# A change to a kernel

A Trainium2 kernel in Tile for eight cores. Each change is traced through the code before it is run; then its result is given, and at the end why.

## The inputs

From the reference program:

~~~python
kernel_name = 'mk_metaformer_d1_conv_nchw256_007682'
~~~

The reference program's inputs, by name, type and shape, before any split over the cores:

~~~text
x: bfloat16 [4, 256, 64, 64]
L0_conv_weight: bfloat16 [256, 256, 3, 3]
L0_conv_bias: bfloat16 [256]
L0_conv_offset_w: bfloat16 [18, 256, 3, 3]
L0_conv_offset_b: bfloat16 [18]
L0_ffn_router_w: bfloat16 [8, 256]
L0_ffn_w1: bfloat16 [8, 256, 256]
L0_ffn_b1: bfloat16 [8, 256]
L0_ffn_w2: bfloat16 [8, 256, 256]
L0_ffn_b2: bfloat16 [8, 256]
~~~

## The kernel

This version passes the check below.

~~~python
import numpy as np
import ml_dtypes
import concourse.bass as bass
import concourse.tile as tile
from concourse import mybir
from contextlib import ExitStack
F32 = mybir.dt.float32
F16 = mybir.dt.float16
BF16 = mybir.dt.bfloat16
U16 = mybir.dt.uint16
U32 = mybir.dt.uint32
I32 = mybir.dt.int32
ALU = mybir.AluOpType
ACTF = mybir.ActivationFunctionType
NT = 4
R = 8
WP = 72
E = 8
REACH = 3.0
SP = ()
C = 192
PAD = 512
M = 18 * 576
def input_shard_spec():
    return {"x": (("core_a", "core_b"), None, None, None)}
def V(ap, dims, off=0):
    return bass.AP(ap.tensor, ap.offset + off, [list(ap.ap[0])] + [list(d) for d in dims])
class K:
    def __init__(self, tc, ins, outs, es):
        self.tc, self.nc, self.ins, self.out, self.es = tc, tc.nc, ins, outs[0], es
    def constants(self):
        nc = self.nc
        tab = np.zeros((4, 32, 16, 2, 8), np.float32)
        m, r2, p8 = np.arange(16)[:, None, None], np.arange(2)[None, :, None], np.arange(8)[None, None, :]
        for g in range(4):
            for k in range(9):
                tab[g, k] = (2 * g + r2) + k // 3 - 1 - (m - 4) + 0 * p8
                tab[g, 9 + k] = p8 + 8 * (m % 2) - 4 - m // 2 + k % 3 - 1 + 0 * r2
        cen = (np.eye(256, dtype=np.float32) - 1.0 / 256).reshape(2, 128, 256).transpose(1, 0, 2)
        mk = np.zeros((128, 3), np.float32)
        mk[:, 1] = 1.0
        self.tab_d = nc.inline_tensor(tab.reshape(128, 256).astype(np.float16), "tab")
        self.cen_d = nc.inline_tensor(np.ascontiguousarray(cen).reshape(128, 512).astype(ml_dtypes.bfloat16), "cen")
        self.id16_d = nc.inline_tensor(np.eye(128, dtype=np.float16), "id16")
        self.idb_d = nc.inline_tensor(np.eye(128).astype(ml_dtypes.bfloat16), "idb")
        self.iota_d = nc.inline_tensor(np.tile(np.arange(8, dtype=np.float32), (128, 1)), "iota8")
        p, q = np.arange(128)[:, None], np.arange(128)[None, :]
        g16 = np.concatenate([p < q, np.ones((128, 128)), p % 16 == q % 16, np.tile(q % 16, (128, 1)),
                              np.tile(np.arange(96), (128, 1)), 2 * (p // 16 == np.arange(8))], 1)
        self.g16_d = nc.inline_tensor(g16.astype(np.float16), "g16")
        g32 = np.concatenate([2 * (p + 128 * np.arange(4)), np.tile(C * np.arange(8), (128, 1))], 1)
        self.g32_d = nc.inline_tensor(g32.astype(np.float32), "g32")
        i = np.arange(36)
        base = np.stack([8 * (i // 9) + (i % 9) // 3 - 1, i % 3 - 1], 1).reshape(72)
        tok = np.arange(512)
        rc = np.concatenate([tok // 64, tok % 64])
        p = np.arange(128)[:, None]
        src = np.concatenate([2 * np.arange(32)[None, :] + p // 64, p % 64], 1)
        far = np.concatenate([np.tile(base, (128, 1)), np.tile(rc, (128, 1)), src], 1)
        self.far_d = nc.inline_tensor(far.astype(np.float32), "far")
        self.top_d = nc.inline_tensor(np.tile(np.array([[0, 32]], np.float32), (128, 1)), "top")
        self.mask_d = nc.inline_tensor(mk, "hmask")
    def pools(self):
        tc, es = self.tc, self.es
        self.cst = es.enter_context(tc.sbuf_pool(name="cst", bufs=1))
        self.wk = es.enter_context(tc.sbuf_pool(name="wk", bufs=2))
        self.sp = es.enter_context(tc.sbuf_pool(name="sp", bufs=4))
        self.ps = es.enter_context(tc.psum_pool(name="ps", bufs=1))
        self.pacc = es.enter_context(tc.psum_pool(name="pacc", bufs=1))
        self.dr = es.enter_context(tc.tile_pool(name="dr", bufs=1, space=bass.MemoryType.DRAM))
    def loads(self, early):
        nc, ins, cst = self.nc, self.ins, self.cst
        pid = nc.sync.partition_id()
        half = nc.sync.snap(pid % 2)
        x = ins["x"]
        self.xr = xr = cst.tile([128, 2, 40, 64], BF16, name="xr")
        xv = x.rearrange("b (a p) h w -> p (b a) h w", p=128)
        for lo, n in ((0, 12), (12, 20)):
            nc.sync.dma_start(out=V(xr[:], [[2560, 2], [1, n * 64]], (4 + lo) * 64),
                              in_=xv[:, :, bass.ds(half * 32 + lo, n), :].rearrange("p a r w -> p a (r w)"))
        self.hm = cst.tile([128, 2], F32, name="hm")
        nc.sync.dma_start(out=self.hm[:], in_=self.mask_d[:, bass.ds(half, 2)])
        self.top = early.tile([128, 1], F32, name="top")
        nc.sync.dma_start(out=self.top[:], in_=self.top_d[:, bass.ds(half, 1)])
        self.o32 = early.tile([128, NT, 128], F32, name="o32")
        def halo(lo, at, q=nc.scalar):
            q.dma_start(out=V(xr[:], [[2560, 2], [1, 256]], at * 64),
                                in_=xv[:, :, lo:lo + 4, :].rearrange("p a r w -> p a (r w)"))
        halo(28, 0)
        self.cen = early.tile([128, 2, 256], BF16, name="cen")
        nc.scalar.dma_start(out=self.cen[:], in_=self.cen_d[:, :])
        self.idb = cst.tile([128, 128], BF16, name="idb")
        nc.scalar.dma_start(out=self.idb[:], in_=self.idb_d[:, :])
        self.own = early.tile([18, 256, 9], BF16, name="own")
        nc.scalar.dma_start(out=self.own[:], in_=ins["L0_conv_offset_w"].rearrange("o c a b -> o c (a b)"))
        halo(32, 36, nc.gpsimd)
        self.tab = early.tile([128, 16, 2, 8], F16, name="tab")
        nc.gpsimd.dma_start(out=self.tab[:], in_=self.tab_d[:, :])
        self.id16 = cst.tile([128, 128], F16, name="id16")
        nc.gpsimd.dma_start(out=self.id16[:], in_=self.id16_d[:, :])
        self.obn = cst.tile([1, 2, 9], BF16, name="obn")
        nc.gpsimd.dma_start(out=self.obn[:], in_=ins["L0_conv_offset_b"].rearrange("(u k s) -> u s k", s=2, u=1))
        self.wn = early.tile([128, 2, 256, 9], BF16, name="wn")
        wv = ins["L0_conv_weight"].rearrange("(h o) c a b -> o h c (a b)", o=128)
        for a in range(2):
            nc.gpsimd.dma_start(out=self.wn[:, a], in_=wv[:, a])
        self.onw = cst.tile([128, 128], BF16, name="onw")
        nc.vector.memset(self.onw[:], 1.0 / 256)
        self.one = cst.tile([1, 128], BF16, name="one")
        nc.vector.memset(self.one[:], 1.0)
        self.of = early.tile([128, NT, 2, WP], F16, name="of")
        nc.gpsimd.memset(self.of[:], 0.0)
        self.cT = early.tile([128, 16, 2, WP], F16, name="cT")
        for r2 in range(2):
            nc.gpsimd.tensor_copy(V(self.cT[:], [[144, 16], [8, 9], [1, 8]], r2 * WP), V(self.tab[:], [[16, 16], [0, 9], [1, 8]], r2 * 8))
    def late_loads(self):
        nc, ins, cst = self.nc, self.ins, self.cst
        self.rwn = cst.tile([8, 256], BF16, name="rwn")
        nc.gpsimd.dma_start(out=self.rwn[:], in_=ins["L0_ffn_router_w"][:, :])
        self.b1n = cst.tile([8, 256], BF16, name="b1n")
        nc.gpsimd.dma_start(out=self.b1n[:], in_=ins["L0_ffn_b1"][:, :])
        self.b2n = cst.tile([8, 256], BF16, name="b2n")
        nc.gpsimd.dma_start(out=self.b2n[:], in_=ins["L0_ffn_b2"][:, :])
        self.cbn = cst.tile([2, 128], BF16, name="cbn")
        nc.gpsimd.dma_start(out=self.cbn[:], in_=ins["L0_conv_bias"].rearrange("(a p) -> a p", p=128))
        self.g16 = cst.tile([128, 616], F16, name="g16")
        nc.gpsimd.dma_start(out=self.g16[:], in_=self.g16_d[:, :])
        self.g32 = cst.tile([128, 12], F32, name="g32")
        nc.gpsimd.dma_start(out=self.g32[:], in_=self.g32_d[:, :])
        self.iot = cst.tile([128, 8], F32, name="iot")
        nc.gpsimd.dma_start(out=self.iot[:], in_=self.iota_d[:, :])
        self.w1 = cst.tile([128, E, 2, 256], BF16, name="w1")
        nc.gpsimd.dma_start(out=self.w1[:], in_=ins["L0_ffn_w1"].rearrange("e (a p) f -> p e a f", p=128))
        self.w2 = cst.tile([128, E, 2, 256], BF16, name="w2")
        nc.gpsimd.dma_start(out=self.w2[:], in_=ins["L0_ffn_w2"].rearrange("e (a p) f -> p e a f", p=128))
    def small_weights(self):
        nc, cst, ps, idb = self.nc, self.cst, self.ps, self.idb
        self.owT = owT = cst.tile([128, 9, 2, 32], BF16, name="owT")
        nc.vector.memset(owT[:], 0.0)
        self.obT = cst.tile([1, 32], BF16, name="obT")
        nc.vector.memset(self.obT[:], 0.0)
        nc.vector.tensor_copy(self.obT[:, 0:18], self.obn[:].rearrange("u s k -> u (s k)"))
        pm = ps.tile([128, 18, 18], BF16, name="pm", tag="mi")
        for k in range(9):
            for a in range(2):
                nc.tensor.transpose(pm[:, k * 2 + a, :], V(self.own[:], [[9, 128]], (a * 128) * 9 + k), idb[0:18, 0:18])
        for a in range(2):
            nc.vector.tensor_copy(
                V(owT[:], [[64, 9], [9, 2], [1, 9]], a * 32),
                V(pm[:], [[36, 9], [1, 2], [2, 9]], a * 18))
    def other_weights(self):
        nc, cst, ps, idb = self.nc, self.cst, self.ps, self.idb
        self.rwT = cst.tile([128, 2, 8], BF16, name="rwT")
        self.b1T = cst.tile([128, 2, 8], F32, name="b1T")
        self.b2T = cst.tile([128, 2, 8], F32, name="b2T")
        self.cbT = cst.tile([128, 2], F32, name="cbT")
        pm2 = ps.tile([128, 64], BF16, name="pm2", tag="mi")
        for a in range(2):
            nc.tensor.transpose(pm2[:, a * 8:a * 8 + 8], self.rwn[:, a * 128:(a + 1) * 128], idb[0:8, 0:8])
            nc.tensor.transpose(pm2[:, 16 + a * 8:24 + a * 8], self.b1n[:, a * 128:(a + 1) * 128], idb[0:8, 0:8])
        for a in range(2):
            nc.tensor.transpose(pm2[:, 40 + a * 8:48 + a * 8], self.b2n[:, a * 128:(a + 1) * 128], idb[0:8, 0:8])
        nc.vector.tensor_copy(self.b2T[:], V(pm2[:], [[8, 2], [1, 8]], 40))
        nc.tensor.transpose(pm2[:, 32:34], self.cbn[:], idb[0:2, 0:2])
        nc.vector.tensor_copy(self.rwT[:], V(pm2[:], [[8, 2], [1, 8]]))
        nc.vector.tensor_copy(self.b1T[:], V(pm2[:], [[8, 2], [1, 8]], 16))
        nc.vector.tensor_copy(self.cbT[:], pm2[:, 32:34])
    def conv_weight(self, k):
        nc = self.nc
        if k == 0:
            self.wT = self.cst.tile([128, 9, 2, 256], BF16, name="wT")
        pw = self.ps.tile([128, 2, 256], BF16, name="pw", tag="ph")
        for a in range(2):
            for oh in range(2):
                nc.tensor.transpose(pw[:, a, oh * 128:(oh + 1) * 128],
                                    V(self.wn[:], [[9, 128]], oh * 2304 + a * 128 * 9 + k), self.idb[:])
        nc.scalar.copy(self.wT[:, k], pw[:])
    def rstd(self, pool, pvar, n, eps, masks=()):
        nc = self.nc
        v = pool.tile([128, n], F32, name="v")
        nc.vector.tensor_scalar(v[:], pvar[:], eps, None, op0=ALU.add)
        y = pool.tile([128, n], F32, name="y")
        yi = y[:].bitcast(I32)
        nc.vector.tensor_scalar(yi, v[:].bitcast(I32), 1, None, op0=ALU.logical_shift_right)
        nc.vector.tensor_scalar(yi, yi, -1.0, float(0x5F3759DF), op0=ALU.mult, op1=ALU.add)
        q = pool.tile([128, n], F32, name="q")
        for _ in range(2):
            nc.vector.tensor_tensor(q[:], y[:], y[:], op=ALU.mult)
            nc.vector.scalar_tensor_tensor(q[:], q[:], -0.5, v[:], op0=ALU.mult, op1=ALU.mult)
            nc.vector.scalar_tensor_tensor(y[:], q[:], 1.5, y[:], op0=ALU.add, op1=ALU.mult)
        for lo, msk in masks:
            nc.vector.tensor_scalar(y[:, lo:lo + 2], y[:, lo:lo + 2], msk, None, op0=ALU.mult)
        hl = pool.tile([128, 2, n], BF16, name="hl")
        nc.vector.tensor_copy(hl[:, 0], y[:])
        nc.vector.tensor_tensor(hl[:, 1], y[:], hl[:, 0], op=ALU.subtract)
        return hl
    def spread(self, hl, n, g0, tag):
        nc = self.nc
        prs = self.ps.tile([128, 512], F32, name="prs", tag=tag, bufs=2 if tag == "pp" else 1)
        for g in range(4):
            for p in range(2):
                nc.tensor.matmul(prs[:, g * 128:(g + 1) * 128], V(hl[:], [[0, 128]], p * n + g0 + g), self.idb[:],
                                 start=p == 0, stop=p == 1)
        return prs
    def variance(self, pvar, sq, g0):
        for g in range(4):
            for a in range(2):
                self.nc.tensor.matmul(pvar[:, g0 + g:g0 + g + 1], sq[:, a, g * 128:(g + 1) * 128], self.onw[:, 0:1],
                                      start=a == 0, stop=a == 1)
    def norm_begin(self, ms, early):
        nc, xr, n = self.nc, self.xr, 4 * len(ms)
        if ms[0] == 0:
            self.xn = early.tile([128, 2, 40, 64], F16, name="xn")
            self.xb = early.tile([128, 2, 8, 320], F16, name="xb")
            self.xc = {}
        pvar = None
        for i, m in enumerate(ms):
            sq = self.wk.tile([128, 2, 512], BF16, name="sq")
            if m < 2:
                pxc = self.pacc.tile([128, 2, 512], F32, name="pxc", tag="acc" if m == 0 else "py")
                half = lambda oh: pxc[:, oh]
            else:
                xc = early.tile([128, 2, 512], F16, name="xcs", bufs=3)
            for oh in range(2):
                if m >= 2:
                    ph = self.ps.tile([128, 512], F32, name="pxh", tag="pp", bufs=2)
                    half = lambda oh: ph[:]
                for a in range(2):
                    nc.tensor.matmul(half(oh), self.cen[:, a, oh * 128:(oh + 1) * 128],
                                     V(xr[:], [[1, 512]], a * 2560 + m * 512), start=a == 0, stop=a == 1)
                if m >= 2:
                    nc.scalar.copy(xc[:, oh], ph[:])
            self.xc[m] = pxc if m < 2 else xc
            nc.scalar.activation(sq[:], self.xc[m][:], ACTF.Square)
            if pvar is None:
                pvar = self.ps.tile([128, n], F32, name="pvar", tag="mi")
            self.variance(pvar, sq, 4 * i)
        return pvar
    def norm_rstd(self, ms, pvar, early):
        masks = [(0, self.hm[:, 0:1])] if 0 in ms else [(4 * ms.index(4) + 2, self.hm[:, 1:2])] if 4 in ms else []
        return self.rstd(early, pvar, 4 * len(ms), 1e-6, masks)
    def norm_end(self, ms, hl, early):
        nc, xn, xb, n = self.nc, self.xn, self.xb, 4 * len(ms)
        for i, m in enumerate(ms):
            prs = self.spread(hl, n, 4 * i, "mi" if m % 2 == 0 else "ph")
            if m < 2:
                prc = early.tile([128, 512], F32, name="prc", bufs=2)
                nc.scalar.copy(prc[:], prs[:])
                prs = prc
            nc.vector.tensor_tensor(V(xn[:], [[2560, 2], [1, 512]], m * 512), self.xc[m][:], V(prs[:], [[0, 2], [1, 512]]), op=ALU.mult)
        for m in ms:
            for a in range(2):
                nc.gpsimd.tensor_copy(V(xb[:], [[8, 8], [320, 8], [1, 8]], a * 2560 + m * 64),
                                      V(xn[:], [[64, 8], [8, 8], [1, 8]], a * 2560 + m * 512))
    def offsets(self, t):
        nc, xn = self.nc, self.xn
        po = self.ps.tile([128, 2, 64], F32, name="po", tag="mi")
        terms = [(k, a) for k in (4, 1, 7, 0, 2, 3, 5, 6, 8) for a in range(2)]
        for n, (k, a) in enumerate(terms):
            dy, dx = k // 3 - 1, k % 3 - 1
            c0, c1 = max(0, -dx), 64 - max(0, dx)
            for g in range(4):
                r0 = 4 + 8 * t + 2 * g + dy
                nc.tensor.matmul(V(po[32 * g:32 * g + 32], [[64, 2], [1, c1 - c0]], c0), self.owT[:, k, a, :],
                                 xn[:, a, r0:r0 + 2, c0 + dx:c1 + dx], start=n == 0, stop=False, skip_group_check=True)
        for g in range(4):
            nc.tensor.matmul(V(po[32 * g:32 * g + 32], [[1, 128]]), self.obT[:], self.one[:], start=False, stop=True, skip_group_check=True)
        nc.scalar.copy(V(self.of[:], [[WP, 2], [1, 64]], t * 2 * WP + 4), po[:])
        nc.scalar.copy(self.o32[:, t], V(po[:], [[1, 128]]))
    def hats(self, t, early):
        nc = self.nc
        if t == 0:
            self.hd = self.dr.tile([NT, 16, M], F16, name="hd")
        h = early.tile([128, 16, 2 * WP], F16, name="h", bufs=2)
        nc.vector.tensor_tensor(h[:], V(self.of[:], [[0, 16], [1, 2 * WP]], t * 2 * WP), V(self.cT[:], [[2 * WP, 16], [1, 2 * WP]]), op=ALU.add)
        hi = h[:].bitcast(U16)
        nc.vector.tensor_scalar(hi, hi, 0x7FFF, None, op0=ALU.bitwise_and)
        nc.vector.tensor_scalar(h[:], h[:], 1.0, 1.0, op0=ALU.min, op1=ALU.subtract)
        d = self.hd[t]
        for g in range(4):
            q = (nc.sync, nc.scalar)[g % 2] if t == 0 else nc.gpsimd
            q.dma_start(out=bass.AP(d.tensor, d.offset + 2 * g * WP, [[576, 18], [M, 16], [1, 2 * WP]]), in_=h[32 * g:32 * g + 18])
    def reach_flag(self, early):
        nc = self.nc
        ab = early.tile([128, NT * 128], F32, name="ab")
        nc.vector.tensor_scalar(ab[:].bitcast(I32), self.o32[:].rearrange("p t f -> p (t f)").bitcast(I32), 0x7FFFFFFF, None, op0=ALU.bitwise_and)
        mx = early.tile([128, 1], F32, name="mx1")
        nc.vector.reduce_max(mx[:], ab[:], axis=mybir.AxisListType.X)
        gt = early.tile([128, 1], BF16, name="gt")
        nc.vector.tensor_scalar(gt[:], mx[:], REACH, 256.0, op0=ALU.is_gt, op1=ALU.mult)
        pf = self.ps.tile([1, 1], F32, name="pf", tag="mi")
        nc.tensor.matmul(pf[:], gt[:], self.onw[:, 0:1], start=True, stop=True)
        fi = early.tile([1, 1], I32, name="fi")
        nc.vector.scalar_tensor_tensor(fi[:], V(self.S[0:1], [[1, 1]], 4), 0.0, pf[:], op0=ALU.min, op1=ALU.add)
        return fi
    def far_conv(self, flag):
        nc, tc, ps = self.nc, self.tc, self.ps
        xv = self.ins["x"].rearrange("b (a p) h w -> p (b a) (h w)", p=128)
        flag = nc.values_load(flag[0:1, 0:1], min_val=0, max_val=128)
        od = self.dr.tile([NT * 18, 512], F32, name="od")
        with tc.If(flag > 0), tc.sbuf_pool(name="far", bufs=1) as fp:
            far = fp.tile([128, 1129], F32, name="far")
            nc.gpsimd.dma_start(out=far[:], in_=self.far_d[:, :])
            do = od[:]
            for g in range(4):
                for s in range(2):
                    nc.gpsimd.dma_start(out=bass.AP(do.tensor, do.offset + s * 512 + g * 128, [[1024, 9], [18 * 512, NT], [1, 128]]),
                                        in_=self.o32[32 * g + 9 * s:32 * g + 9 * s + 9])
            xT = fp.tile([128, 32, 256], F16, name="fxT")
            vr = fp.tile([128, 32], F32, name="fvr")
            xf = fp.tile([128, 2, 128], BF16, name="xf")
            sq = fp.tile([128, 256], F32, name="fsq")
            with tc.For_i(0, 32, 1) as b:
                nc.gpsimd.dma_start(out=xf[:], in_=xv[:, :, bass.ds(b * 128, 128)])
                px = ps.tile([128, 256], F32, name="px", tag="ph")
                for a in range(2):
                    nc.tensor.matmul(px[:], xf[:, a, :], self.cen[:, a, :], start=a == 0, stop=a == 1)
                nc.scalar.activation(sq[:], px[:], ACTF.Square)
                nc.vector.reduce_sum(vr[:, bass.ds(b, 1)], sq[:], axis=mybir.AxisListType.X)
                nc.vector.tensor_copy(xT[:, bass.ds(b, 1), :].rearrange("p u c -> p (u c)"), px[:])
            nc.vector.tensor_scalar(vr[:], vr[:], 1.0 / 256, None, op0=ALU.mult)
            hl = self.rstd(fp, vr, 32, 1e-6)
            rs = fp.tile([128, 32], F32, name="frs")
            nc.vector.tensor_tensor(rs[:], hl[:, 0], hl[:, 1], op=ALU.add)
            nc.vector.tensor_tensor(xT[:], xT[:], V(rs[:], [[1, 32], [0, 256]]), op=ALU.mult)
            nc.vector.tensor_scalar(far[:, 72:584], far[:, 72:584], self.top[:], None, op0=ALU.add)
            p = fp.tile([128, 2, 512], F32, name="fp")
            h = [fp.tile([128, 512], F32, name=f"fh{i}") for i in range(2)]
            hx = fp.tile([128, 512], F16, name="fhx")
            S = fp.tile([128, 512], F16, name="fS")
            blk = fp.tile([128, 256], F16, name="blk")
            wk = fp.tile([128, 2, 256], BF16, name="fwk")
            smp = fp.tile([128, 2, 512], F16, name="fsmp")
            pa = self.acc
            pw = self.pacc.tile([128, 2, 512], F32, name="pw2", tag="py")
            def hat(dst, pos, src):
                nc.vector.tensor_scalar(h[0][:], pos, src, None, op0=ALU.subtract)
                nc.vector.tensor_scalar(h[1][:].bitcast(I32), h[0][:].bitcast(I32), 0x7FFFFFFF, None, op0=ALU.bitwise_and)
                nc.vector.tensor_scalar(dst, h[1][:], 1.0, 1.0, op0=ALU.min, op1=ALU.subtract)
            def zero(t):
                for a in range(2):
                    nc.vector.memset(t[:, a], 0.0)
            def add(dst, src):
                nc.vector.tensor_copy(h[0][:], src)
                nc.vector.tensor_tensor(dst, dst, h[0][:], op=ALU.add)
            with tc.For_i(0, NT, 1) as t:
                zero(pw)
                with tc.For_i(0, 9, 1) as k:
                    i = t * 9 + k
                    nc.gpsimd.dma_start(out=p[:], in_=od[bass.ds(i * 2, 2), :].rearrange("s f -> (s f)").partition_broadcast(128))
                    for s in range(2):
                        nc.vector.tensor_tensor(p[:, s], p[:, s], far[:, 72 + 512 * s:584 + 512 * s], op=ALU.add)
                        nc.vector.tensor_scalar(p[:, s], p[:, s], far[:, bass.ds(i * 2 + s, 1)], None, op0=ALU.add)
                    hat(hx[:], p[:, 1], far[:, 1128:1129])
                    nc.vector.tensor_copy(wk[:], self.wT[:, bass.ds(k, 1)].rearrange("p u a o -> p (u a) o"))
                    zero(pa)
                    with tc.For_i(0, 32, 1) as b:
                        hat(S[:], p[:, 0], far[:, bass.ds(b + 1096, 1)])
                        nc.vector.tensor_tensor(S[:], S[:], hx[:], op=ALU.mult)
                        nc.vector.tensor_copy(blk[:], xT[:, bass.ds(b, 1), :].rearrange("p u c -> p (u c)"))
                        for a in range(2):
                            pb = ps.tile([128, 512], F32, name="pb", tag="ph")
                            nc.tensor.matmul(pb[:], blk[:, a * 128:(a + 1) * 128], S[:], start=True, stop=True)
                            add(pa[:, a], pb[:])
                    nc.vector.tensor_copy(smp[:], pa[:])
                    for oh in range(2):
                        pb = ps.tile([128, 512], F32, name="pb", tag="ph")
                        for a in range(2):
                            nc.tensor.matmul(pb[:], wk[:, a, oh * 128:(oh + 1) * 128], smp[:, a, :], start=a == 0, stop=a == 1)
                        add(pw[:, oh], pb[:])
                xt = self.xr[:, :, bass.ds(t * 8 + 4, 8), :].rearrange("p a r w -> p a (r w)")
                nc.vector.tensor_tensor(xt, xt, pw[:], op=ALU.add)
            nc.vector.memset(self.wT[:].rearrange("p k a o -> p (k a o)"), 0.0)
            zero(self.acc)
    def blocks(self, t):
        nc = self.nc
        if t == 0:
            self.xT = self.cst.tile([128, NT, 8, 256], F16, name="xT")
        for jj in range(2):
            pt = self.ps.tile([128, 4, 256], F16, name="pt", tag="ph")
            for j4 in range(4):
                for a in range(2):
                    nc.tensor.transpose(pt[:, j4, a * 128:(a + 1) * 128],
                                        self.xb[:, a, jj * 4 + j4, 64 * t:64 * t + 128], self.id16[:])
            nc.any.tensor_copy(self.xT[:, t, jj * 4:jj * 4 + 4, :], pt[:])
    def sample(self, t, k):
        nc, sp = self.nc, self.sp
        groups = (0, 1, 3, 6) if t == 0 else (0, 3, 6)
        if k in groups:
            self.k0 = k
            n = 576 * (([*groups, 9])[groups.index(k) + 1] - k)
            self.xh = self.wk.tile([128, 2, 1728], F16, name="xh")
            self.yh = self.wk.tile([128, 1728], F16, name="yh")
            d = self.hd[t]
            for s in range(2):
                nc.sync.dma_start(out=self.xh[:, s, 0:n], in_=bass.AP(d.tensor, d.offset + s * M + (9 + k) * 576, [[0, 16], [2 * M, 8], [1, n]]))
            nc.sync.dma_start(out=self.yh[:, 0:n], in_=bass.AP(d.tensor, d.offset + k * 576, [[M, 16], [0, 8], [1, n]]))
        o = (k - self.k0) * 576
        S = sp.tile([128, 8, 9, 16], F16, name="S")
        nc.vector.tensor_tensor(V(S[:], [[16, 71], [8, 2], [1, 8]]), V(self.xh[:], [[8, 71], [1736, 2], [1, 8]], o),
                                V(self.yh[:], [[8, 71], [8, 2], [1, 8]], o), op=ALU.mult)
        self.S = S
        smp = sp.tile([128, 2, 512], F16, name="smp")
        for a in range(2):
            pp = self.ps.tile([128, 512], F32, name="pp", tag="pp", bufs=2)
            for n, j in enumerate((0, 2, 4, 6, 1, 3, 5, 7)):
                c0, c1 = max(0, 8 * j - 4), min(64, 8 * j + 12)
                nc.tensor.matmul(V(pp[:], [[64, 8], [1, c1 - c0]], c0), self.xT[:, t, j, a * 128:(a + 1) * 128],
                                 V(S[:], [[144, 8], [1, c1 - c0]], j * 16 + c0 - (8 * j - 4)),
                                 start=n == 0, stop=n == 7, skip_group_check=True)
            nc.scalar.copy(smp[:, a, :], pp[:])
        return smp
    def weigh(self, t, k, smp):
        nc = self.nc
        if k == 0:
            self.acc = self.pacc.tile([128, 2, 512], F32, name="acc", tag="acc")
        for oh in range(2):
            for a in range(2):
                nc.tensor.matmul(self.acc[:, oh, :], self.wT[:, k, a, oh * 128:(oh + 1) * 128], smp[:, a, :],
                                 start=k == 0 and a == 0, stop=k == 8 and a == 1)
    def post(self, t):
        nc, wk, ps, lt = self.nc, self.wk, self.ps, self.late
        acc = self.acc
        tt = lt.tile([128, 2, 512], F32, name="tt", bufs=3)
        tb = lt.tile([128, 2, 512], F16, name="tb")
        for a in range(2):
            nc.vector.scalar_tensor_tensor(tt[:, a, :], acc[:, a, :], self.cbT[:, a:a + 1],
                                           V(self.xr[:], [[1, 512]], a * 2560 + (4 + 8 * t) * 64),
                                           op0=ALU.add, op1=ALU.add)
        nc.vector.tensor_copy(tb[:], tt[:])
        sparse = t in SP
        if sparse:
            xin = lt.tile([128, PAD + 1024, 2], F16, name="xin", bufs=2)
            nc.vector.memset(xin[:, 0:PAD], 0.0)
            nc.vector.memset(xin[:, PAD + 512:], 0.0)
            lnw = V(xin[:], [[1, 2], [2, 512]], PAD * 2)
            lnc = lambda a, lo, n: V(xin[:], [[2, n]], (PAD + lo) * 2 + a)
        else:
            ln = lt.tile([128, 2, 512], F16, name="ln", bufs=2)
            lnw = ln[:]
            lnc = lambda a, lo, n: ln[:, a, lo:lo + n]
        pmean = ps.tile([128, 512], F32, name="pmean", tag="mi")
        for a in range(2):
            nc.tensor.matmul(pmean[:], self.onw[:], tb[:, a, :], start=a == 0, stop=a == 1)
        xc = lt.tile([128, 2, 512], F16, name="xc")
        nc.vector.tensor_tensor(xc[:], tt[:], V(pmean[:], [[0, 2], [1, 512]]), op=ALU.subtract)
        sq = wk.tile([128, 2, 512], BF16, name="sq")
        nc.scalar.activation(sq[:], xc[:], ACTF.Square)
        pvar = ps.tile([128, 4], F32, name="pvar", tag="mi")
        self.variance(pvar, sq, 0)
        hl = self.rstd(lt, pvar, 4, 1e-5)
        prs = self.spread(hl, 4, 0, "mi")
        nc.vector.tensor_tensor(lnw, xc[:], V(prs[:], [[0, 2], [1, 512]]), op=ALU.mult)
        (nc.vector if sparse else nc.gpsimd).tensor_tensor(tt[:], tt[:], lnw, op=ALU.add)
        pl = ps.tile([128, 4, 8], F32, name="pl", tag="mi")
        for g in range(4):
            for a in range(2):
                nc.tensor.matmul(pl[:, g, :], lnc(a, g * 128, 128), self.rwT[:, a, :], start=a == 0, stop=a == 1)
        lg = lt.tile([128, 4, 8], F32, name="lg")
        nc.vector.tensor_copy(lg[:], pl[:])
        mx = lt.tile([128, 4, 8], F32, name="mx")
        mi = lt.tile([128, 4, 8], U32, name="mi")
        for g in range(4):
            nc.vector.max(mx[:, g, :], lg[:, g, :])
            nc.vector.max_index(mi[:, g, :], mx[:, g, :], lg[:, g, :])
        mif = lt.tile([128, 4, 2], F32, name="mif")
        nc.vector.tensor_copy(mif[:], mi[:, :, 0:2])
        dd = lt.tile([128, 4, 2], F32, name="dd")
        nc.vector.tensor_tensor(dd[:, :, 0], mx[:, :, 0], mx[:, :, 1], op=ALU.subtract)
        nc.vector.tensor_tensor(dd[:, :, 1], mx[:, :, 1], mx[:, :, 0], op=ALU.subtract)
        nc.scalar.activation(dd[:], dd[:], ACTF.Tanh, scale=0.5)
        nc.vector.tensor_scalar(dd[:], dd[:], 1.0, 0.5, op0=ALU.add, op1=ALU.mult)
        ws = lt.tile([128, 4], F32, name="ws")
        nc.vector.tensor_tensor(ws[:], dd[:, :, 0], dd[:, :, 1], op=ALU.add)
        nc.vector.tensor_scalar(ws[:], ws[:], 1e-12, None, op0=ALU.max)
        nc.vector.reciprocal(ws[:], ws[:])
        nc.vector.tensor_tensor(dd[:], dd[:], V(ws[:], [[1, 4], [0, 2]]), op=ALU.mult)
        cm = lt.tile([128, 4, 8], BF16, name="cm", bufs=4)
        oh = lt.tile([128, 2, 4, 8], F32, name="oh")
        e0 = lt.tile([128, 2, 4, 8], F32, name="e0")
        for s in range(2):
            nc.vector.tensor_tensor(oh[:, s], V(self.iot[:], [[0, 4], [1, 8]]), V(mif[:], [[2, 4], [0, 8]], s), op=ALU.is_equal)
            nc.vector.tensor_tensor(e0[:, s], oh[:, s], V(dd[:], [[2, 4], [0, 8]], s), op=ALU.mult)
        nc.vector.tensor_tensor(cm[:], e0[:, 0], e0[:, 1], op=ALU.add)
        st = dict(t=t, tt=tt, lnc=lnc, cm=cm)
        if sparse:
            self.route(st, xin, oh, mif, dd)
        else:
            self.spread_weights(st)
        return st
    def spread_weights(self, st):
        nc, ps, lt, t, cm = self.nc, self.ps, self.late, st["t"], st["cm"]
        pc = ps.tile([8, 512], BF16, name="pc", tag="mi")
        for g in range(4):
            nc.tensor.transpose(pc[:, g * 128:(g + 1) * 128], cm[:, g, :], self.idb[:])
        cmT = lt.tile([8, 512], BF16, name="cmT", bufs=3)
        nc.vector.tensor_copy(cmT[:], pc[:])
        if not hasattr(self, "cb_d"):
            self.cb_d = self.dr.tile([NT, 8, 512], BF16, name="cb_d")
        dq = nc.sync if t == NT - 1 else nc.gpsimd
        dq.dma_start(out=self.cb_d[t], in_=cmT[:])
        cb = lt.tile([128, 8, 512], BF16, name="cb", bufs=2)
        sc = self.cb_d[t]
        dq.dma_start(out=cb[:], in_=bass.AP(sc.tensor, sc.offset, [[0, 128], [1, 4096]]))
        st["cmT"], st["cb"] = cmT, cb
    def route(self, st, xin, oh, mif, dd):
        nc, ps, lt, g16 = self.nc, self.ps, self.late, self.g16
        tri, one, e16 = g16[:, 0:128], g16[:, 128:256], g16[:, 256:384]
        m = lt.tile([128, 4, 8], F16, name="m")
        nc.vector.tensor_tensor(m[:], oh[:, 0], oh[:, 1], op=ALU.add)
        pk = ps.tile([128, 4, 8], F32, name="pk", tag="mi")
        nc.tensor.matmul(pk[:], tri, m[:], start=True, stop=False, skip_group_check=True)
        for d in range(1, 4):
            nc.tensor.matmul(pk[:, d:4], one, m[:, 0:4 - d], start=False, stop=d == 3, skip_group_check=True)
        pa = lt.tile([128, 4, 8], F32, name="pa2")
        nc.vector.tensor_tensor(pa[:], pk[:], V(self.g32[:], [[0, 4], [1, 8]], 4), op=ALU.add)
        sel = lt.tile([128, 2, 4, 8], F32, name="sel")
        nc.vector.tensor_tensor(sel[:], oh[:], V(pa[:], [[0, 2], [1, 32]]), op=ALU.mult)
        pos = lt.tile([128, 8], F32, name="pos")
        nc.vector.reduce_sum(pos[:], sel[:].rearrange("p s g e -> p (s g) e"), axis=mybir.AxisListType.X)
        rk = lt.tile([128, 2, 4], F32, name="rk")
        for s in range(2):
            nc.vector.scalar_tensor_tensor(rk[:, s], mif[:, :, s], -float(C), pos[:, s * 4:s * 4 + 4], op0=ALU.mult, op1=ALU.add)
        rm = lt.tile([128, 1], F32, name="rm")
        nc.vector.reduce_max(rm[:], rk[:].rearrange("p s g -> p (s g)"), axis=mybir.AxisListType.X)
        ov = lt.tile([128, 1], BF16, name="ov")
        nc.vector.tensor_scalar(ov[:], rm[:], float(C) - 0.5, 256.0, op0=ALU.is_gt, op1=ALU.mult)
        po = ps.tile([1, 1], F32, name="pov", tag="mi")
        nc.tensor.matmul(po[:], ov[:], self.onw[:, 0:1], start=True, stop=True)
        st["over"] = lt.tile([1, 1], I32, name="over", bufs=2)
        nc.vector.tensor_copy(st["over"][:], po[:])
        nc.vector.tensor_scalar(pos[:], pos[:], float(8 * C - 1), None, op0=ALU.min)
        pi = lt.tile([128, 3, 8], I32, name="pi")
        nc.vector.tensor_copy(pi[:, 0], pos[:])
        nc.vector.tensor_scalar(pi[:, 1], pi[:, 0], 15, None, op0=ALU.bitwise_and)
        nc.vector.tensor_scalar(pi[:, 2], pi[:, 0], 4, None, op0=ALU.logical_shift_right)
        lh = lt.tile([128, 2, 8], F32, name="lh")
        nc.vector.tensor_copy(lh[:], pi[:, 1:3])
        pix = ps.tile([128, 96], F32, name="pix", tag="mi")
        for n in range(8):
            A = lt.tile([128, 128], F16, name="A", bufs=2)
            B = lt.tile([128, 96], F16, name="B", bufs=2)
            nc.vector.tensor_scalar(A[:], g16[:, 384:512], lh[:, 0, n:n + 1], self.g32[:, n % 4:n % 4 + 1], op0=ALU.is_equal, op1=ALU.mult)
            nc.vector.tensor_scalar(B[:], g16[:, 512:608], lh[:, 1, n:n + 1], None, op0=ALU.is_equal)
            nc.tensor.matmul(pix[:], A[:], B[:], start=n == 0, stop=n == 7)
        idx = lt.tile([128, 96], U16, name="idx")
        nc.vector.tensor_scalar(idx[:], pix[:], 2.0 * PAD, 2.0 * (PAD + 511), op0=ALU.add, op1=ALU.min)
        xs = lt.tile([128, 8 * C, 2], F16, name="xs", bufs=1)
        for c in range(3):
            nc.gpsimd.indirect_copy(xs[:, c * 512:(c + 1) * 512], xin[:], idx[:, c * 32:(c + 1) * 32], i_know_this_is_slow=True)
        F = lt.tile([128, 8, 8], F16, name="F")
        nc.vector.tensor_tensor(F[:], V(pos[:], [[1, 8], [0, 8]]), V(g16[:], [[0, 8], [1, 8]], 608), op=ALU.mult)
        pf = ps.tile([128, 64], F32, name="pf2", tag="mi")
        nc.tensor.matmul(pf[:], e16, F[:], start=True, stop=True)
        idx2 = lt.tile([128, 64], U16, name="idx2", bufs=2)
        nc.vector.tensor_copy(idx2[:], pf[:])
        d16 = lt.tile([128, 4, 2], F16, name="d16")
        nc.vector.tensor_copy(d16[:], dd[:])
        wb = lt.tile([128, 2, 512], F16, name="wb", bufs=2)
        for s in range(2):
            pb = ps.tile([128, 512], F32, name="pwb", tag="mi")
            for g in range(4):
                nc.tensor.matmul(pb[:, g * 128:(g + 1) * 128], V(d16[:], [[0, 128]], g * 2 + s), self.id16[:], start=True, stop=True)
            nc.scalar.copy(wb[:, s], pb[:])
        st.update(xs=xs, idx2=idx2, wb=wb)
    def few_in(self, st, e):
        nc = self.nc
        if e == 0:
            st["ys"] = self.late.tile([128, 8 * C, 2], F16, name="ys", bufs=1)
        ph = self.ps.tile([128, 2, C], F32, name="ph", tag="ph")
        hs = self.sp.tile([128, 2, C], BF16, name="hs")
        for f in range(2):
            for a in range(2):
                nc.tensor.matmul(ph[:, f], self.w1[:, e, a, f * 128:(f + 1) * 128], V(st["xs"][:], [[2, C]], e * C * 2 + a),
                                 start=a == 0, stop=a == 1)
            nc.scalar.activation(hs[:, f], ph[:, f], ACTF.Gelu, bias=self.b1T[:, f, e:e + 1])
        st[e] = hs
    def few_out(self, st, e):
        nc = self.nc
        if e % 2 == 0:
            st["py"] = self.pacc.tile([128, 2, 512], F32, name="py", tag="py")
        for oh in range(2):
            o = st["py"][:, e % 2, oh * C:(oh + 1) * C]
            for f in range(2):
                nc.tensor.matmul(o, self.w2[:, e, f, oh * 128:(oh + 1) * 128], st[e][:, f], start=f == 0, stop=f == 1)
            nc.vector.tensor_scalar(V(st["ys"][:], [[2, C]], e * C * 2 + oh), o, self.b2T[:, oh, e:e + 1], None, op0=ALU.add)
    def combine(self, st):
        nc, lt = self.nc, self.late
        ga = lt.tile([128, 2, 512, 2], F16, name="ga")
        for s in range(2):
            nc.gpsimd.indirect_copy(ga[:, s], st["ys"][:], st["idx2"][:, s * 32:(s + 1) * 32], i_know_this_is_slow=True)
        for s in range(2):
            nc.vector.tensor_tensor(ga[:, s], ga[:, s], V(st["wb"][:], [[1, 512], [0, 2]], s * 512), op=ALU.mult)
        nc.vector.tensor_tensor(ga[:, 0], ga[:, 0], ga[:, 1], op=ALU.add)
        rs = lt.tile([128, 2, 512], BF16, name="rs", bufs=2)
        nc.vector.tensor_tensor(rs[:], st["tt"][:], V(ga[:], [[1, 2], [2, 512]]), op=ALU.add)
        st["rs"] = rs
    def crowded(self, st):
        nc, tc = self.nc, self.tc
        flag = nc.values_load(st["over"][0:1, 0:1], min_val=0, max_val=128)
        with tc.If(flag > 0):
            d = dict(st)
            self.spread_weights(d)
            for e in range(E):
                self.expert_in(d, e, "ph")
                self.expert_out(d, e)
            nc.vector.tensor_tensor(st["rs"][:], st["tt"][:], d["py"][:], op=ALU.add)
    def expert_in(self, st, e, tag, lo=0, n=512):
        nc = self.nc
        hs = V(self.sp.tile([128, 2, 512], BF16, name="hs")[:], [[512, 2], [1, n]])
        for f in range(2):
            ph = self.ps.tile([128, n], F32, name="ph", tag=tag, bufs=2 if tag == "pp" else 1)
            for a in range(2):
                nc.tensor.matmul(ph[:], self.w1[:, e, a, f * 128:(f + 1) * 128], st["lnc"](a, lo, n), start=a == 0, stop=a == 1)
            nc.scalar.activation(hs[:, f, :], ph[:], ACTF.Gelu, bias=self.b1T[:, f, e:e + 1])
        nc.vector.tensor_tensor(hs, hs, V(st["cb"][:], [[0, 2], [1, n]], e * 512 + lo), op=ALU.mult)
        st[e] = hs
    def expert_out(self, st, e, lo=0, n=512):
        nc = self.nc
        if e == 0:
            if lo == 0:
                st["py"] = self.pacc.tile([128, 2, 512], F32, name="py", tag="py")
            for oh in range(2):
                nc.tensor.matmul(st["py"][:, oh, lo:lo + n], self.b2n[:, oh * 128:(oh + 1) * 128], st["cmT"][:, lo:lo + n],
                                 start=True, stop=False, skip_group_check=True)
        for oh in range(2):
            for f in range(2):
                nc.tensor.matmul(st["py"][:, oh, lo:lo + n], self.w2[:, e, f, oh * 128:(oh + 1) * 128], st[e][:, f, :],
                                 start=False, stop=e == E - 1 and f == 1, skip_group_check=True)
    def finish(self, t, st, lo=0, n=512):
        nc, tc = self.nc, self.tc
        if t in SP:
            rs = st["rs"]
        else:
            rs = self.late.tile([128, 2, n], BF16, name=f"rs{n}", bufs=2)
            nc.vector.tensor_tensor(rs[:], st["tt"][:, :, lo:lo + n], st["py"][:, :, lo:lo + n], op=ALU.add)
        recv = self.late.tile([128, 8, 2, n], BF16, name=f"recv{n}", bufs=512 // n)
        with tc.collective(replica_groups=[list(range(8))], shared_outs=[recv[:]], sems=1) as cc:
            (sem,) = cc.sems
            inc = cc.remote_dma_broadcast_einops(recv[:].rearrange("p r a f -> p r (a f)"), rs[:].rearrange("p a f -> p (a f)"),
                                                 remote_sem=sem, repeat="R p f -> S p R f")
            cc.wait_inc(sem, inc, acquire=[recv[:]])
        ov = self.out.rearrange("b (a p) (h t r) w -> t b h a p (r w)", p=128, h=2, t=NT)
        for b in range(4):
            for h in range(2):
                (nc.gpsimd if t == 0 else nc.sync).dma_start(out=ov[t, b, h].rearrange("a p f -> p a f")[:, :, lo:lo + n], in_=recv[:, 2 * b + h])
    def run(self):
        tc = self.tc
        self.constants()
        self.pools()
        st, moe = {}, []
        def steps(t):
            if t not in SP:
                runs = [(0, 512)] if t < NT - 1 else [(0, 256), (256, 256)]
                work = [(e, *r) for r in runs for e in range(E)]
                def out(i):
                    e, lo, n = work[i]
                    self.expert_out(st[t], e, lo, n)
                    if e == E - 1:
                        self.finish(t, st[t], lo, n)
                for i, (e, lo, n) in enumerate(work):
                    def f(tag, i=i, e=e, lo=lo, n=n):
                        self.expert_in(st[t], e, tag, lo, n)
                        if i:
                            out(i - 1)
                    yield f
                yield lambda tag: out(len(work) - 1)
                return
            for e in range(E):
                def f(tag, e=e):
                    self.few_in(st[t], e)
                    if e:
                        self.few_out(st[t], e - 1)
                yield f
            def g(tag):
                self.few_out(st[t], E - 1)
                self.combine(st[t])
            yield g
            if t in SP:
                def h(tag):
                    self.crowded(st[t])
                    self.finish(t, st[t])
                yield h
        def slot(t, k, smp):
            i = t * 9 + k + 1
            nxt = self.sample(i // 9, i % 9) if i < 9 * NT else None
            self.weigh(t, k, smp)
            return nxt
        with tc.sbuf_pool(name="early", bufs=1) as early:
            self.loads(early)
            self.small_weights()
            near, rest = [0, 1], [2, 3, 4]
            hl = self.norm_rstd(near, self.norm_begin(near, early), early)
            self.norm_end(near, hl, early)
            self.offsets(0)
            self.hats(0, early)
            pv = self.norm_begin(rest, early)
            self.blocks(0)
            for k in range(2):
                self.conv_weight(k)
            hl = self.norm_rstd(rest, pv, early)
            smp = self.sample(0, 0)
            self.norm_end(rest, hl, early)
            self.late_loads()
            self.offsets(1)
            self.hats(1, early)
            for k in range(2, 9):
                self.conv_weight(k)
            self.blocks(1)
            for k in range(9):
                smp = slot(0, k, smp)
                if k == 0:
                    self.offsets(2)
                    self.hats(2, early)
                    self.blocks(2)
                if k == 2:
                    self.offsets(3)
                    self.hats(3, early)
                    self.blocks(3)
                if k == 7:
                    flag = self.reach_flag(early)
                    self.other_weights()
            self.far_conv(flag)
        self.late = self.es.enter_context(tc.sbuf_pool(name="late", bufs=1, reuse_waits="tile"))
        st[0] = self.post(0)
        todo = {t: list(steps(t)) for t in range(NT)}
        def do(t, n=1, tag="ph"):
            for _ in range(min(n, len(todo[t]))):
                todo[t].pop(0)(tag)
        for t in range(1, NT):
            for k in range(9):
                smp = slot(t, k, smp)
                if t == 1 and k >= 6:
                    do(0)
                if t == 2:
                    do(0 if todo[0] else 1)
                if t == 3 and k < 6:
                    do(1)
            st[t] = self.post(t)
        do(2, 9, "pp")
        do(3, 99, "pp")
def kernel(tc, ins, outs):
    with ExitStack() as es:
        K(tc, ins, outs, es).run()
~~~

## The check

Each version is built for the chip and then run in the instruction-level simulator with its race detector on. The run must end, and the outputs must be finite and agree with the reference within bounds. A version can fail by a data race, a semaphore race, a deadlock, NaN or inf, wrong values, a read of memory that it has not written, or a refusal by the build. The simulator fills memory that was never written with NaN and refuses most reads of bytes that still belong to an earlier tile. Tile gives a tile its slot at its first write; tiles of one tag take their slots in the order in which the code first writes them, while other ready work may be reordered; a deadlock over slots is found when the kernel is built.

## Change 1, to the kernel above

~~~diff
--- before.py
+++ after.py
@@ -17,9 +17,9 @@
 WP = 72
 E = 8
 REACH = 3.0
-SP = ()
+SP = (0, 1)
 C = 192
-PAD = 512
+PAD = 0
 M = 18 * 576
 def input_shard_spec():
     return {"x": (("core_a", "core_b"), None, None, None)}
@@ -421,7 +421,7 @@
     def post(self, t):
         nc, wk, ps, lt = self.nc, self.wk, self.ps, self.late
         acc = self.acc
-        tt = lt.tile([128, 2, 512], F32, name="tt", bufs=3)
+        tt = lt.tile([128, 2, 512], F32, name="tt", bufs=4)
         tb = lt.tile([128, 2, 512], F16, name="tb")
         for a in range(2):
             nc.vector.scalar_tensor_tensor(tt[:, a, :], acc[:, a, :], self.cbT[:, a:a + 1],
@@ -430,9 +430,7 @@
         nc.vector.tensor_copy(tb[:], tt[:])
         sparse = t in SP
         if sparse:
-            xin = lt.tile([128, PAD + 1024, 2], F16, name="xin", bufs=2)
-            nc.vector.memset(xin[:, 0:PAD], 0.0)
-            nc.vector.memset(xin[:, PAD + 512:], 0.0)
+            xin = lt.tile([128, PAD + 512, 2], F16, name="xin", bufs=2)
             lnw = V(xin[:], [[1, 2], [2, 512]], PAD * 2)
             lnc = lambda a, lo, n: V(xin[:], [[2, n]], (PAD + lo) * 2 + a)
         else:
@@ -578,7 +576,7 @@
     def few_out(self, st, e):
         nc = self.nc
         if e % 2 == 0:
-            st["py"] = self.pacc.tile([128, 2, 512], F32, name="py", tag="py")
+            st["py"] = self.pacc.tile([128, 2, 512], F32, name="py", tag="py" if st["t"] < SP[-1] else "acc")
         for oh in range(2):
             o = st["py"][:, e % 2, oh * C:(oh + 1) * C]
             for f in range(2):
@@ -594,17 +592,47 @@
         nc.vector.tensor_tensor(ga[:, 0], ga[:, 0], ga[:, 1], op=ALU.add)
         rs = lt.tile([128, 2, 512], BF16, name="rs", bufs=2)
         nc.vector.tensor_tensor(rs[:], st["tt"][:], V(ga[:], [[1, 2], [2, 512]]), op=ALU.add)
-        st["rs"] = rs
-    def crowded(self, st):
-        nc, tc = self.nc, self.tc
-        flag = nc.values_load(st["over"][0:1, 0:1], min_val=0, max_val=128)
+        st["rs"], st["ga"] = rs, ga
+    def crowded(self, sts):
+        nc, tc, ps, lt = self.nc, self.tc, self.ps, self.late
+        fl = lt.tile([1, 2], I32, name="fl")
+        nc.vector.tensor_tensor(fl[:, 0:1], sts[0]["over"][:], sts[1]["over"][:], op=ALU.add)
+        nc.vector.scalar_tensor_tensor(fl[:, 1:2], V(sts[1]["ga"][0:1], [[1, 1]]), 3.0e38, fl[:, 0:1], op0=ALU.is_gt, op1=ALU.add)
+        flag = nc.values_load(fl[0:1, 1:2], min_val=0, max_val=257)
+        cd = self.dr.tile([8, 512], BF16, name="cd")
         with tc.If(flag > 0):
-            d = dict(st)
-            self.spread_weights(d)
-            for e in range(E):
-                self.expert_in(d, e, "ph")
-                self.expert_out(d, e)
-            nc.vector.tensor_tensor(st["rs"][:], st["tt"][:], d["py"][:], op=ALU.add)
+            we = self.wk.tile([128, 2, 512], BF16, name="sq")
+            hs = self.sp.tile([128, 2, 512], BF16, name="hs")
+            be = lt.tile([128, 2], F32, name="be")
+            cbe = lt.tile([128, 2, 512], F16, name="tb")[:, 0].bitcast(BF16)
+            cmT = lt.tile([8, 512], BF16, name="cmT", bufs=3)
+            py = self.pacc.tile([128, 2, 512], F32, name="pyc", tag="acc")
+            for st in sts:
+                tt = st["tt"]
+                pc = ps.tile([8, 512], BF16, name="pc", tag="mi")
+                for g in range(4):
+                    nc.tensor.transpose(pc[:, g * 128:(g + 1) * 128], st["cm"][:, g, :], self.idb[:])
+                nc.vector.tensor_copy(cmT[:], pc[:])
+                nc.gpsimd.dma_start(out=cd[:], in_=cmT[:])
+                for oh in range(2):
+                    nc.tensor.matmul(py[:, oh, :], self.b2n[:, oh * 128:(oh + 1) * 128], cmT[:], start=True, stop=True)
+                nc.vector.tensor_tensor(tt[:], tt[:], py[:], op=ALU.add)
+                with tc.For_i(0, E, 1) as e:
+                    nc.gpsimd.dma_start(out=cbe, in_=cd[bass.ds(e, 1), :].rearrange("s f -> (s f)").partition_broadcast(128))
+                    nc.vector.tensor_copy(we[:, 0], self.w1[:, bass.ds(e, 1)].rearrange("p u a f -> p (u a f)"))
+                    nc.vector.tensor_copy(we[:, 1], self.w2[:, bass.ds(e, 1)].rearrange("p u a f -> p (u a f)"))
+                    nc.vector.tensor_copy(be[:], self.b1T[:, :, bass.ds(e, 1)].rearrange("p f u -> p (f u)"))
+                    for f in range(2):
+                        ph = ps.tile([128, 512], F32, name="ph", tag="ph")
+                        for a in range(2):
+                            nc.tensor.matmul(ph[:], we[:, 0, a * 256 + f * 128:a * 256 + (f + 1) * 128], st["lnc"](a, 0, 512), start=a == 0, stop=a == 1)
+                        nc.scalar.activation(hs[:, f, :], ph[:], ACTF.Gelu, bias=be[:, f:f + 1])
+                    nc.vector.tensor_tensor(hs[:], hs[:], V(cbe, [[0, 2], [1, 512]]), op=ALU.mult)
+                    for oh in range(2):
+                        for f in range(2):
+                            nc.tensor.matmul(py[:, oh, :], we[:, 1, f * 256 + oh * 128:f * 256 + (oh + 1) * 128], hs[:, f, :], start=f == 0, stop=f == 1)
+                    nc.vector.tensor_tensor(tt[:], tt[:], py[:], op=ALU.add)
+                nc.vector.tensor_copy(st["rs"][:], tt[:])
     def expert_in(self, st, e, tag, lo=0, n=512):
         nc = self.nc
         hs = V(self.sp.tile([128, 2, 512], BF16, name="hs")[:], [[512, 2], [1, n]])
@@ -632,14 +660,16 @@
         if t in SP:
             rs = st["rs"]
         else:
-            rs = self.late.tile([128, 2, n], BF16, name=f"rs{n}", bufs=2)
+            rs = self.late.tile([128, 2, n], BF16, name="rs", bufs=2)
             nc.vector.tensor_tensor(rs[:], st["tt"][:, :, lo:lo + n], st["py"][:, :, lo:lo + n], op=ALU.add)
-        recv = self.late.tile([128, 8, 2, n], BF16, name=f"recv{n}", bufs=512 // n)
-        with tc.collective(replica_groups=[list(range(8))], shared_outs=[recv[:]], sems=1) as cc:
+        if lo == 0:
+            self.recv = self.late.tile([128, 8192], BF16, name="recv")
+        recv = V(self.recv[:], [[2 * n, 8], [n, 2], [1, n]], lo * 16)
+        with tc.collective(replica_groups=[list(range(8))], shared_outs=[recv], sems=1) as cc:
             (sem,) = cc.sems
-            inc = cc.remote_dma_broadcast_einops(recv[:].rearrange("p r a f -> p r (a f)"), rs[:].rearrange("p a f -> p (a f)"),
+            inc = cc.remote_dma_broadcast_einops(V(self.recv[:], [[2 * n, 8], [1, 2 * n]], lo * 16), rs[:].rearrange("p a f -> p (a f)"),
                                                  remote_sem=sem, repeat="R p f -> S p R f")
-            cc.wait_inc(sem, inc, acquire=[recv[:]])
+            cc.wait_inc(sem, inc, acquire=[recv])
         ov = self.out.rearrange("b (a p) (h t r) w -> t b h a p (r w)", p=128, h=2, t=NT)
         for b in range(4):
             for h in range(2):
@@ -676,11 +706,6 @@
                 self.few_out(st[t], E - 1)
                 self.combine(st[t])
             yield g
-            if t in SP:
-                def h(tag):
-                    self.crowded(st[t])
-                    self.finish(t, st[t])
-                yield h
         def slot(t, k, smp):
             i = t * 9 + k + 1
             nxt = self.sample(i // 9, i % 9) if i < 9 * NT else None
@@ -730,13 +755,17 @@
         for t in range(1, NT):
             for k in range(9):
                 smp = slot(t, k, smp)
-                if t == 1 and k >= 6:
-                    do(0)
-                if t == 2:
-                    do(0 if todo[0] else 1)
-                if t == 3 and k < 6:
-                    do(1)
+                if t == 3 and k < 5:
+                    do(0, 2 if k < 4 else 1)
             st[t] = self.post(t)
+        for _ in range(4):
+            do(2, 1, "pp")
+            do(1, 2)
+        do(1)
+        do(2, 4, "pp")
+        self.crowded([st[t] for t in SP])
+        for t in SP:
+            self.finish(t, st[t])
         do(2, 9, "pp")
         do(3, 99, "pp")
 def kernel(tc, ins, outs):
~~~

### Trace

1. Hunks in order.
- `SP = (0, 1)`, `PAD = 0`: `route`, `few_in`, `few_out`, `combine` become live for t=0,1.
- `tt` goes to 4 slots.
- `xin` becomes [128,512,2]; its memsets go.
- `few_out`: tag "py" for t=0, "acc" for t=1.
- `combine` keeps `ga`; `crowded` is rewritten with one flag, one `tc.If`, and expert loops over `sq`, `hs`, `be`, `tb`, `cmT`, `pyc` (acc), `pc` (mi), `ph` and DRAM `cd`.
- `finish`: one tag "rs", one `recv` [128,8192] viewed by `lo*16`.
- The `steps` tail is dropped; `run` has a new order of `do`, `crowded`, `finish`.

2. Does PAD=0 leave an index out of range? `idx` is `pix + 0`, min 1022. The table holds `2 * (p + 128*g)`, at most 1022, and `xin` has 1024 elements per partition. An unfilled slot gives 0, which is token 0; its `ys` row is never gathered. The removed memsets covered only the pads, and `lnw` with `[[1, 2], [2, 512]]` writes all 1024 elements. Index units match the other gather: `idx2` is 2*pos, at most 3070, into 3072 elements.

3. Is the newly live routing arithmetic right? `tri` gives the count of p<q, and the `one` matmuls add earlier groups, so `pk` is a rank. Adding C*e from `g32` column 4 on gives positions up to 1535 after the min. `lh` splits pos into &15 and >>4 (0..95). `A` holds even numbers up to 1022, exact in fp16; both pointer scalars are F32. `F` holds 2*pos up to 3070, even and below 4096, so exact in fp16. Column n*8+c, partition q gives token 128g+16c+q in both gathers. On overflow, colliding sums are clamped to 1022 and `over` is set because rank > 191.5. The values agree.

4. Is `sel` legal? `tensor_tensor(sel[:], oh[:], V(pa[:], [[0, 2], [1, 32]]))` pairs [128,2,4,8] with [128,2,32]. The counts are equal (64) and the element order is the same. Whether the builder demands identical shapes is not shown by the printed lines; this remains a small open risk of refusal.

5. Single-slot `xs`: `post(1)` writes xs(1) before the code reaches `few_in(st[0])`, which sits in t==3. Is this a slot cycle? xs(1) needs the release of xs(0), after the eight `few_in(0,e)`. Those need xs(0), `w1`, `b1T`, tag "ph" (last used by `blocks(3)` and `far_conv`), and `hs` slots freed by `few_out(0,·)`. `few_out(0)` needs tag "py", idle since `far_conv`, and `ys`. None of these reads anything from `post(1)` onward. The "mi" tiles after xs in `route` (`pf2`, `pwb`) do not read xs, so `post(2)` and slots 2 and 3 can proceed. Ready later work may move ahead, so the wait ends. `ys` and `ga` follow: ys(1) waits for combine(0), already earlier in code.

6. Step counts. todo[0] has 9 steps: k=0..3 take 2 each, k=4 takes 1, total 9. todo[1]: 4*2+1=9. todo[2]: 4+4=8 of 9, leaving `out(7)` and `finish(2)` after `crowded`. Every step is consumed.

7. PSUM. Tags: mi 1 bank, ph 1, pp 2, acc 2, py 2, eight in all. Does `few_out(1)` on "acc" meet a live acc? acc(3) is last read in `post(3)`, before `do(1,2)` in code. Meanwhile py(2) occupies tag "py" with open accumulation; `pyc` and the t=1 tiles are in other banks, so their start does not clear its bits. In `few_out`, two groups share a bank (oh=0 and oh=1); the first is finished before the second's start, and the PSUM page of the Trainium skill says a first matmul clears bits, not data. The read of oh=0 against the PE write of oh=1 in that bank is ordered by Tile's bank tracking.

8. `crowded` flag: `over` ≤128 each, sum ≤256, plus the comparison gives ≤257, equal to max_val. The `ga` operand is fp16, written by combine(1), so the flag also comes after it. Everything in it is SBUF on VectorE.

9. `crowded` body. First trip e=0: `cbe` takes `cd` row 0, written from `cmT`; `we[:, 0]` takes w1[:,0], a*256+f*128 matching [a,f]; `we[:, 1]` takes w2 with f*256+oh*128. e=4 and e=7 differ only by the offset. Each matmul pair starts and stops, then `tt` gains `py`. The bias term is added once before the loop. For the second st, `cd`, `cmT` and `hs` are rewritten after their readers, dependences that Tile tracks on the tiles. `cbe` is a bf16 view of an fp16 tile, so offsets are unchanged. `rs` was made by `combine` and is overwritten last. If not taken, nothing is needed from it later.

10. Slots held across `crowded`: `hs` has 4, one held by st2's expert 7; `cmT` has 3, for t=3 and this one; `tb` is free after `post(3)`; `tt` has four for four t; `xin` two for two. `ln` and `cb` serve only t=2,3.

11. `rs`: rs0, rs1, then finish(2) and two halves at t=3, on two slots. rs(2) waits for the send of rs0, which is earlier in code. No cycle.

12. `recv`: can peers write recv(1) while recv(0) still drains? A single slot is reused, with new tiles at `lo == 0`; the collective names the region in `shared_outs`, and ready signals to peers follow this core's dependences. For t=3, lo=256 gives offset 4096 and spans 8*512=4096 elements, ending at 8192, disjoint from the first half. The broadcast view with `[2 * n, 8], [1, 2 * n]` names the same bytes as `recv`. The internals of `tc.collective` are not printed.

13. SBUF space. Constants 57888, wk 24832, sp 25600. Late: tt 16384, tb 2048, xin 4096, ln 4096, xc 2048, cmT 3072, cb 16384, xs and ys 12288, wb 4096, ga 4096, rs 4096, recv 16384, small tiles about 3744, giving 92832. The total of these pools is 201152 against about 208 KiB, about 11,700 bytes spare.

14. Weighing. No definite fault was met. The riskiest new access is xs(1) into the single `xs` slot before the code's reads of xs(0); it closes because `few_in` reads only `st["xs"]`, `w1`, `b1T`. Smaller doubts are the `sel` operand shape and the hidden collective internals. The forecast is a pass, with a slot deadlock or a builder refusal as the likeliest alternatives.

Verdict before the run: it passes the check (chance of passing: 73 in 100).

### Result

The version passed the check.

## Why change 1 passed

A near version deadlocked:

~~~text
concourse.bass_interp.DeadlockException: Deadlock detected!
Tile tt_2701 (needed by I-2703, InstTensorScalarPtr from kernel.py::427) is waiting for a slot of tag 'tt' (without tag= or offset=, a tile's tag is its name) of pool 'late' (bufs=3); all of that tag's slots are held by tt_1347, tt_1796, tt_2245.
Tile py_2827 (needed by I-2828, InstMatmult from kernel.py::585) is waiting for a slot of tag 'acc' of pool 'pacc' (bufs=1); all of that tag's slots are held by acc_2368.
Tile ph_2924 (needed by I-2925, InstMatmult from kernel.py::644) is waiting for a slot of tag 'pp' of pool 'ps' (bufs=2); all of that tag's slots are held by ph_2881, ph_2885.
[cut]
~~~

From that version to this one:

~~~diff
--- before.py
+++ after.py
@@ -20,5 +20,5 @@
 SP = (0, 1)
 C = 192
-PAD = 512
+PAD = 0
 M = 18 * 576
 def input_shard_spec():
@@ -422,5 +422,5 @@
         nc, wk, ps, lt = self.nc, self.wk, self.ps, self.late
         acc = self.acc
-        tt = lt.tile([128, 2, 512], F32, name="tt", bufs=3)
+        tt = lt.tile([128, 2, 512], F32, name="tt", bufs=4)
         tb = lt.tile([128, 2, 512], F16, name="tb")
         for a in range(2):
@@ -431,7 +431,5 @@
         sparse = t in SP
         if sparse:
-            xin = lt.tile([128, PAD + 1024, 2], F16, name="xin", bufs=2)
-            nc.vector.memset(xin[:, 0:PAD], 0.0)
-            nc.vector.memset(xin[:, PAD + 512:], 0.0)
+            xin = lt.tile([128, PAD + 512, 2], F16, name="xin", bufs=2)
             lnw = V(xin[:], [[1, 2], [2, 512]], PAD * 2)
             lnc = lambda a, lo, n: V(xin[:], [[2, n]], (PAD + lo) * 2 + a)
@@ -663,5 +661,5 @@
             rs = st["rs"]
         else:
-            rs = self.late.tile([128, 2, n], BF16, name=f"rs{n}", bufs=2)
+            rs = self.late.tile([128, 2, n], BF16, name="rs", bufs=2)
             nc.vector.tensor_tensor(rs[:], st["tt"][:, :, lo:lo + n], st["py"][:, :, lo:lo + n], op=ALU.add)
         if lo == 0:
~~~

The rule comes from the code and the message: `tt` of t=0 and t=1 must outlive the first write of `tt` for t=3. `crowded` adds expert results into `sts`' `tt` after `post(3)` in code order, so all four `tt` tiles are live at once. `bufs=4` gives each one a slot.

The near version had `bufs=3`. Its message shows `tt_2701` waiting while `tt_1347`, `tt_1796` and `tt_2245` hold all the slots. The blocked instruction I-2703 is the `scalar_tensor_tensor` in `post(3)` that reads `acc`. While it is blocked, `acc_2368` keeps tag "acc", so `py_2827` in `few_out` for t=1 cannot start. `combine` for t=1 needs that `py`. The flag of `crowded` reads t=1's `ga`, so `crowded` cannot run and t=0's `tt` is never released. The cycle closes. The wait of `ph_2924` on "pp" is likely a consequence: unfinished t=1 steps keep `hs` slots.

In the kernel before the change, t=0's `tt` was last read in `finish`, whose steps the code placed before `post(3)`, so three slots sufficed. The fault was found while building, so nothing reached a chip.

The trace in hindsight. The forecast was right. The deciding fact is a clause of step 10, "`tt` has four for four t"; it was not followed into the cycle through "acc", and step 14 named `xs` as the riskiest access instead. Step 7 did place the last read of acc(3) in `post(3)` before t=1's `few_out`, which is half of the cycle. The recount of slots, step counts, indices and the 201152-byte sum agrees. The result settles the `sel` shape doubt of step 4 for the build. Step 12's claim that ready signals follow the core's dependences rested on `tc.collective`, which is not printed.

To carry over. When a change moves the last use of a tile behind the first write of a later tile of its tag, count the tiles live at that write against `bufs`, and check whether the release depends on a buffer that the blocked write itself would free.
